# A change to a kernel

A Trainium2 kernel in raw Bass. Each change is traced through the code before it is run; then its result is given, and at the end why.

## The inputs

The reference program's inputs, by name, type and shape:

~~~text
L0_attn_x: float32 [16, 256, 128]
L0_attn_Wq: float32 [128, 128]
L0_attn_bq: float32 [128]
L0_attn_Wk: float32 [128, 128]
L0_attn_bk: float32 [128]
L0_attn_Wv: float32 [128, 128]
L0_attn_bv: float32 [128]
L0_attn_Wo: float32 [128, 128]
L0_attn_bo: float32 [128]
L0_attn_nrope_freq: float32 [1]
L0_ffn_W: float32 [128, 128]
L0_ffn_Wp: float32 [32, 128]
L0_ffn_bp: float32 [32]
L0_ffn_sim: float32 [32, 4]
L0_ffn_temp: float32 [1]
L0_ffn_Wd0: float32 [1, 128]
L0_ffn_Wu0: float32 [128, 1]
L0_ffn_Wd1: float32 [2, 128]
L0_ffn_Wu1: float32 [128, 2]
L0_ffn_Wd2: float32 [4, 128]
L0_ffn_Wu2: float32 [128, 4]
L0_ffn_Wd3: float32 [8, 128]
L0_ffn_Wu3: float32 [128, 8]
~~~

## The kernel

This version passes the check below. Parts that the changes do not touch are left out, as marked.

~~~python
import math
import numpy as np
import concourse.bass as bass
from concourse import mybir
from concourse.alu_op_type import AluOpType as ALU
from contextlib import ExitStack
F32 = mybir.dt.float32
BF16 = mybir.dt.bfloat16
F32R = mybir.dt.float32r
ACT = mybir.ActivationFunctionType
AX = mybir.AxisListType
B, T, E = 16, 256, 128
P = 128
HEADS, HD = 2, 64
ROT = 16
TILES = T // P
PAIRS = B // 2
PT = 2 * TILES
UNITS = 4
VW = E + 1
VT = HEADS * VW
STEPS = PAIRS + 4
RANKS = [1, 2, 4, 8]
EXPERTS = len(RANKS)
RANK = sum(RANKS)
FIRST = [sum(RANKS[:e]) for e in range(EXPERTS)]
PROJ = 32
RW = PROJ + 2 * RANK
ZW = RW + E
BANK = 512
ROWS = 4 * E + PROJ + 2
AT_BV, AT_BO, AT_BP, AT_TEMP, AT_FREQ = 2 * E, 3 * E, 4 * E, 4 * E + PROJ, 4 * E + PROJ + 1
QK_SCALE = HD ** -0.5
EPS = 1e-5
CLAMP_MAX = float(np.log(1.0 / 0.01))
BASE_SPAN, BASE_LOW = 3400.0, 8300.0
ANGLE_STEP = 2.0 * math.pi / (T - 1)
def layer(nc, x, w_attn, vectors, w_ffn, w_down, sim, out):
# ... lines 39 to 41 left out
    with ctx:
        def sb(name, shape, dt=F32):
            return ctx.enter_context(nc.sbuf_tensor(name, shape, dt))
        def bank(name, n=1):
            return ctx.enter_context(nc.psum_tensor(name, [P, n * BANK], F32))
        def sem(name):
            return ctx.enter_context(nc.semaphore(name))
        ident = sb("ident", [P, P])
        ident_r = sb("ident_r", [P, P], F32R)
        ones = sb("ones", [P, P])
        ones_bf = sb("ones_bf", [P, P], BF16)
        power = sb("power", [P, PT])
        eps, one = sb("eps", [P, PT]), sb("one", [P, PT])
# ... lines 55 to 67 left out
        wu_up = sb("wu_up", [P, PT, E], F32R)
        wu_low = sb("wu_low", [P, PT, E], F32R)
# ... lines 70 to 96 left out
        sq_z, var_z, rsz = sb("sq_z", [P, PT, E]), sb("var_z", [P, PT]), sb("rsz", [P, PT])
# ... lines 98 to 123 left out
        gated = sb("gated", [P, PT, 2, 16], F32R)
        gated_t = sb("gated_t", [P, P], F32R)
# ... lines 126 to 129 left out
        ps_m = bank("ps_m")
        ps_z = bank("ps_z", 2)
        ps_s = [ps_ss[:, 0:BANK], ps_ss[:, BANK:2 * BANK]]
        def z_tiles(n):
            two = ps_ss if last_pair(n) else ps_z
            return two[:, :].rearrange("p (k c) -> p k c", k=2)[:, :, 0:2 * ZW].rearrange("p k (t c) -> p k t c", t=2)
        def qkv_bank(n, t):
            return (ps_s[0], ps_s[1], ps_q, ps_m)[t] if isinstance(n, int) and n == 0 else ps_q
# ... lines 138 to 153 left out
        qkt_done, qkt_out = sem("qkt_done"), sem("qkt_out")
# ... lines 155 to 162 left out
        x2t_done, x2t_out = sem("x2t_done"), sem("x2t_out")
# ... lines 164 to 166 left out
        route_link, gated_ready = sem("route_link"), sem("gated_ready")
        dt_done, dt_out = sem("dt_done"), sem("dt_out")
        z_done, varz, eps_z, rstdz = sem("z_done"), sem("varz"), sem("eps_z"), sem("rstdz")
        out_ready = sem("out_ready")
        x2n_half, x2t_half_done, x2t_half, z_half, out_half = (
            sem("x2n_half"), sem("x2t_half_done"), sem("x2t_half"), sem("z_half"), sem("out_half"))
        def last_pair(n):
            return isinstance(n, int) and n == PAIRS - 1
        def on(s, lag):
            return not isinstance(s, int) or 0 <= s - lag < PAIRS
        def past(n, k):
            return not isinstance(n, int) or n >= k
        def rows(n, t=0, tiles=1):
            return bass.ds(n * (PT * E) + t * E, tiles * E)
        block = ctx.enter_context(nc.Block())
        @block.sync
        def _(sp):
# ... lines 184 to 189 left out
            with sp.Fori(0, PAIRS - 1) as n:
                sp.wait_ge(out_ready, n + 1)
                sp.dma_start(out_d[:, bass.ds(n * 2, 2), :],
                             x_all[:, bass.ds(n * (2 * T), 2 * T)].rearrange("p (b c) -> p b c", b=2)).then_inc(stored, 16)
# ... lines 194 to 198 left out
        def _(pool):
            pool.memset(ident[:, :], 0.0).then_inc(pool_consts, 1)
            pool.iota(pos[:, :], pattern=[[1, TILES]], base=0, channel_multiplier=TILES,
                      allow_small_or_imprecise_dtypes=True).then_inc(rope_link, 1)
            pool.iota(expo[:, :], pattern=[[1, ROT]], base=0, channel_multiplier=0,
                      allow_small_or_imprecise_dtypes=True).then_inc(rope_link, 1)
            pool.wait_ge(pool_consts, 1)
            pool.affine_select(out=ident[:, :], in_=ident[:, :], compare_op=ALU.not_equal, fill=1.0,
                               base=0, pattern=[[-1, P]], channel_multiplier=1).then_inc(pool_consts, 1)
            pool.wait_ge(pool_consts, 2)
            pool.tensor_copy(ident_r[:, :], ident[:, :]).then_inc(ident_ready, 1)
            pool.memset(one[:, :], 1.0).then_inc(pool_consts, 1)
            pool.memset(eps[:, :], EPS).then_inc(pool_consts, 1)
            pool.memset(power[:, :], -0.5).then_inc(pool_consts, 1)
            pool.memset(v_all[:, :].rearrange("p (t c) -> p t c", c=VW)[:, :, E:VW], 1.0).then_inc(pool_consts, 1)
            pool.memset(wu_raw[:, :, :, :], 0.0).then_inc(pool_consts, 1)
            pool.memset(gated[:, :, :, :].bitcast(F32), 0.0).then_inc(pool_consts, 1)
            pool.memset(wu_up[:, :, :].bitcast(F32), 0.0).then_inc(pool_consts, 1)
            pool.memset(wu_low[:, :, :].bitcast(F32), 0.0).then_inc(pool_consts, 1)
            def rope(n, b):
                pool.wait_ge(qkv_out, n * 4 + 2 * b + 2)
                g = qk[:, 2 * b:2 * b + 2, :, :].rearrange("p t g c -> p (t g) c")
                spatial = g[:, :, 2 * ROT:4 * ROT]
                swapped = spatial.rearrange("p g (h i) -> p g h i", h=2)[:, :, ::-1, :]
                pool.tensor_tensor(turn[:, b, :, :, :], swapped,
                                   sin_x[:, :, :, :, :].rearrange("p t g h i -> p (t g) h i"), ALU.mult).then_inc(rope_mid, 1)
                pool.wait_ge(rope_mid, n * 4 + 2 * b + 1)
                pool.tensor_tensor(spatial, spatial,
                                   cos_x[:, :, :, :, :].rearrange("p t g h i -> p (t g) (h i)"), ALU.mult).then_inc(rope_mid, 1)
                pool.wait_ge(rope_mid, n * 4 + 2 * b + 2)
                pool.tensor_tensor(spatial, spatial,
                                   turn[:, b, :, :, :].rearrange("p g h i -> p g (h i)"), ALU.add).then_inc(rope_done, 1)
            def norm_rows(n, mean, ve, rs, nm, var, link, done, shifted=None):
                pool.wait_ge(var, n + 1)
                pool.tensor_tensor(rs[:, :], ve[:, :], power[:, :], ALU.pow).then_inc(link, 1)
                pool.wait_ge(link, n + 1)
                last = pool.tensor_tensor(nm[:, :], mean[:, :], rs[:, :], ALU.mult)
                if shifted is not None:
                    last.then_inc(shifted, 1)
                    pool.wait_ge(shifted, n + 1)
                    last = pool.tensor_tensor(nm[:, :], nm[:, :], one[:, :], ALU.add)
                last.then_inc(done, 1)
            def inverse_lengths(n):
                pool.wait_ge(norm_ready, n + 1)
                pool.tensor_tensor(inv_norm[:, :], norm2[:, :], power[:, :], ALU.pow).then_inc(inv_norm_ready, 1)
            def step(s):
                before_last = last_pair(s - 2)
                if on(s, 0):
                    if past(s, 1):
                        pool.wait_ge(xn_ready, s)
                    norm_rows(s, mean1, ve1, rs1, nm1, var1, pool1, rstd1, unshifted1)
                if isinstance(s, int) and s == 0:
                    pool.wait_ge(rope_link, 6)
                    pool.tensor_tensor(inv_freq[:, :], freq_c[:, 3:4].to_broadcast([P, ROT]), expo[:, :], ALU.pow).then_inc(inv_ready, 1)
                if on(s, 3):
                    pool.wait_ge(vary, s - 2)
                    pool.tensor_tensor(var_y[:, :], var_y[:, :], eps[:, :], ALU.add).then_inc(eps_y, 1)
                    pool.wait_ge(eps_y, s - 2)
                    pool.tensor_tensor(rsy[:, :], var_y[:, :], power[:, :], ALU.pow).then_inc(rstdy, 1)
                    if last_pair(s - 3):
                        inverse_lengths(s - 4)
                if on(s, 1):
                    if isinstance(s, int) and s == 1:
                        pool.wait_ge(tables_ready, 4)
                    rope(s - 1, 0)
                if on(s, 3):
                    if past(s - 3, 1):
                        pool.wait_ge(x2n_ready, s - 3)
                    norm_rows(s - 3, mean2, ve2, rs2, nm2, var2, pool2, rstd2)
                if on(s, 4):
                    pool.wait_ge(varz, s - 3)
                    pool.tensor_tensor(var_z[:, :], var_z[:, :], eps[:, :], ALU.add).then_inc(eps_z, 1)
                    pool.wait_ge(eps_z, s - 3)
                    pool.tensor_tensor(rsz[:, :], var_z[:, :], power[:, :], ALU.pow).then_inc(rstdz, 1)
                if on(s, 1):
                    rope(s - 1, 1)
                if isinstance(s, int) and s == 1:
                    pool.wait_ge(post_link, 2)
                    pool.tensor_tensor(sim_n[:, :], sim_sq[:, :], power[0:PROJ, 0:EXPERTS], ALU.pow).then_inc(sim_norm, 1)
                if on(s, 3) and not before_last:
                    inverse_lengths(s - 3)
            pool.wait_ge(pool_consts, 5)
            for s in range(4):
                step(s)
            with pool.Fori(4, PAIRS) as s:
                step(s)
            for s in range(PAIRS, STEPS):
                step(s)
        @block.scalar
        def _(act):
            act.dma_start(vec[:, :], vectors.partition_broadcast(P)).then_inc(vec_loaded, 16)
            act.dma_start(ffn_raw[:, :], w_ffn).then_inc(ffn_loaded, 16)
            act.dma_start(down_raw[:, :], w_down).then_inc(ffn_loaded, 16)
            act.dma_start(sim_raw[:, :], sim).then_inc(ffn_loaded, 16)
            act.wait_ge(vec_loaded, 16)
            act.activation(freq_c[:, 1:2], vec[:, AT_FREQ:AT_FREQ + 1], ACT.Exp, scale=-1.0).then_inc(rope_link, 1)
            def exps(n, u):
                act.wait_ge(max_ready, n * 4 + u + 1)
                if past(n, 1):
                    act.wait_ge(pt_done, n * 4 + u - 3)
                for j in range(TILES):
                    last = act.activation(probs[:, u, j, :], ps_s[u % 2][:, j * T:(j + 1) * T], ACT.Exp,
                                          bias=neg_max[:, u, j:j + 1])
                last.then_inc(probs_ready, 1)
            def qkt(n, b):
                act.wait_ge(qkt_done, n * 2 + b + 1)
                if past(n, 1):
                    act.wait_ge(scores_done, n * 4 + 2 * b - 2)
                act.activation(qk_t[:, b, :, :], ps_m[:, :].rearrange("p (a t) -> p a t", a=2), ACT.Copy).then_inc(qkt_out, 1)
            def probs_turned(n, u):
                act.wait_ge(pt_done, n * 4 + u + 1)
                if past(n, 1):
                    act.wait_ge(pv_done, n * 4 + u - 3)
                act.activation(probs_t[:, u, :, :], ps_p[:, :].rearrange("p (a t) -> p a t", a=TILES), ACT.Copy).then_inc(pt_out, 1)
            def qkv(n, t):
                act.wait_ge(qkv_done, n * 4 + t + 1)
                if past(n, 1):
                    act.wait_ge(qkt_done, n * 2 + t // 2 - 1)
                act.activation(qk[:, t, :, :].rearrange("p g c -> p (g c)"), qkv_bank(n, t)[:, 0:2 * E], ACT.Copy)
                if isinstance(n, int) and n == 0 and t == 0:
                    act.wait_ge(pool_consts, 6)
                act.activation(v_all[:, bass.ds(n * (PT * VT) + t * VT, VT)].rearrange("p (h c) -> p h c", h=HEADS)[:, :, 0:E],
                               qkv_bank(n, t)[:, 2 * E:4 * E].rearrange("p (h c) -> p h c", h=HEADS), ACT.Copy).then_inc(qkv_out, 1)
            def normalise(n, half):
                if half == 0:
                    act.wait_ge(rstd1, n + 1)
                    if past(n, 1):
                        act.wait_ge(xt_done, n)
                for t in (2 * half, 2 * half + 1):
                    last = act.activation(xn[:, t, :], x_all[:, rows(n, t)], ACT.Identity,
                                          bias=nm1[:, t:t + 1], scale=rs1[:, t:t + 1])
                if half:
                    last.then_inc(xn_ready, 1)
            def variance(src, half, squares, var, done):
                for t in (2 * half, 2 * half + 1):
                    last = act.activation(squares[:, t, :], src(t), ACT.Square, scale=E ** -0.5, accum_out=var[:, t:t + 1])
                if half:
                    last.then_inc(done, 1)
            def variance_y(n, half):
                act.wait_ge(y_ready, n * 4 + 2 * half + 2)
                if past(n, 1) and half == 0:
                    act.wait_ge(rstdy, n)
                variance(lambda t: y_all[:, rows(n, t)], half, sq_y, var_y, vary)
            def variance_z(n, half):
                if half or not last_pair(n):
                    act.wait_ge(z_done, n + 1)
                else:
                    act.wait_ge(z_half, 1)
                if half == 0:
                    if past(n, 1):
                        act.wait_ge(rstdz, n)
                variance(lambda t: z_tiles(n)[:, t // 2, t % 2, RW:ZW], half, sq_z, var_z, varz)
            def rows_turned(src, dst, done):
                act.activation(dst[:, :, :].rearrange("p t c -> p (t c)"), src[:, :], ACT.Copy).then_inc(done, 1)
            def step(s):
                first = isinstance(s, int) and s == 0
                e, f, a, c, d = s, s - 1, s - 2, s - 3, s - 4
                E_, F_, A_, C_, D_ = on(s, 0), on(s, 1), on(s, 2), on(s, 3), on(s, 4)
                second = isinstance(s, int) and s == 1
                if E_ and not second:
                    normalise(e, 0)
                if F_:
                    qkv(f, 2)
                if D_:
                    variance_z(d, 0)
                    variance_z(d, 1)
                if A_:
                    probs_turned(a, 1)
                    exps(a, 2)
                if second:
                    normalise(e, 0)
                if E_:
                    normalise(e, 1)
                if F_:
                    qkv(f, 3)
                if A_:
                    probs_turned(a, 2)
                    exps(a, 3)
                if C_ and last_pair(c):
                    act.wait_ge(x2t_half_done, 1)
                    act.wait_ge(r_done, c)
                    act.activation(x2n_t[:, 0:2, :].rearrange("p t c -> p (t c)"), ps_q[:, 0:2 * P], ACT.Copy).then_inc(x2t_half, 1)
                    act.wait_ge(x2t_done, c + 1)
                    act.activation(x2n_t[:, 2:4, :].rearrange("p t c -> p (t c)"), ps_m[:, 0:2 * P], ACT.Copy).then_inc(x2t_out, 1)
                elif C_:
                    act.wait_ge(x2t_done, c + 1)
                    if past(c, 1):
# ... lines 386 to 391 left out
                if E_:
                    act.wait_ge(xt_done, e + 1)
                    if past(e, 1):
                        act.wait_ge(qkv_done, e * 4)
                    rows_turned(ps_q, xn_up, xt_out)
                if first:
                    act.wait_ge(rope_angles, 1)
                    act.activation(waves[:, :, :, :], angle[:, 2:4, :, :], ACT.Sin).then_inc(rope_waves, 1)
                if A_:
                    probs_turned(a, 3)
                if A_ and last_pair(a):
                    variance_y(a, 1)
                if C_:
                    act.wait_ge(r_done, c + 1)
                    if past(c, 1):
                        act.wait_ge(gated_ready, c)
                    act.activation(route[:, :, :].rearrange("p (k t) c -> p k t c", k=2), z_tiles(c)[:, :, :, PROJ:RW], ACT.Copy)
                    act.activation(proj_sq[:, :, :].rearrange("p (k t) c -> p k t c", k=2), z_tiles(c)[:, :, :, 0:PROJ],
                                   ACT.Square).then_inc(r_out, 1)
                if F_ and not second:
                    qkt(f, 0)
                if A_ and not last_pair(a):
                    variance_y(a, 1)
                if C_:
                    act.wait_ge(logits_ready, c + 1)
                    act.activation(expl[:, :, :], logit[:, :, :], ACT.Exp).then_inc(exps_ready, 1)
                if E_:
                    qkv(e, 0)
                if first:
                    act.wait_ge(heat_in, 1)
                    act.activation(heat[:, 0:1], heat[:, 1:2], ACT.Exp).then_inc(heat_ready, 1)
                if F_:
                    exps(f, 0)
                    qkt(f, 1)
                if E_:
                    qkv(e, 1)
                if C_:
                    act.wait_ge(dt_done, c + 1)
                    if past(c, 1):
                        act.wait_ge(z_done, c)
                    act.activation(gated_t[:, :], ps_m[:, 0:P], ACT.Copy).then_inc(dt_out, 1)
                if F_:
                    probs_turned(f, 0)
                    exps(f, 1)
            for s in range(4):
                step(s)
            with act.Fori(4, PAIRS) as s:
                step(s)
            for s in range(PAIRS, STEPS):
                step(s)
        @block.vector
        def _(dve):
            dve.memset(ones_bf[:, :], 1.0).then_inc(dve_consts, 1)
            dve.memset(ones[:, :], 1.0).then_inc(dve_consts, 1)
            dve.memset(bias_r[:, :, :].rearrange("p t c -> p (t c)").bitcast(F32), 0.0).then_inc(dve_consts, 1)
            for x_, r in enumerate(RANKS):
# ... lines 448 to 450 left out
            def link(ins, chain, least=0):
                links[chain] = max(links.get(chain, 0), least) + 1
                ins.then_inc(chain, 1)
                dve.wait_ge(chain, links[chain])
            def split(at, n, outs):
                b, r1, r2 = bias[:, at:at + n], part[:, 0, at:at + n], part[:, 1, at:at + n]
                hi, mid = part_bf[:, 0, at:at + n], part_bf[:, 1, at:at + n]
                link(dve.tensor_copy(hi, b), bias_link)
                link(dve.tensor_tensor(r1, b, hi, ALU.subtract), bias_link)
                link(dve.tensor_copy(mid, r1), bias_link)
                link(dve.tensor_tensor(r2, r1, mid, ALU.subtract), bias_link)
                for row, src in ((0, hi), (32, mid), (64, r2)):
                    last = dve.tensor_copy(outs(row), src if len(outs(row).shape) == 2
                                           else src.unsqueeze(1).to_broadcast([1, 2, n]))
                return last
            def tile_stats(src, stats, half):
                for t in (2 * half, 2 * half + 1):
                    last = dve.bn_stats(stats[:, t, :], src(t))
                return last
            def variance(n, stats, tmp, ve, link_, var, rstd, mean=None):
                gap, dev, gap2 = tmp[:, 0, :], tmp[:, 1, :], tmp[:, 2, :]
                if past(n, 1):
                    dve.wait_ge(rstd, n)
                dve.wait_ge(link_, n * 3 + 1)
                dve.tensor_tensor(gap, stats[:, :, 1], stats[:, :, 4], ALU.subtract).then_inc(link_, 1)
                dve.scalar_tensor_tensor(dev, stats[:, :, 2], EPS * E, stats[:, :, 5], ALU.add, ALU.add)
                dve.wait_ge(link_, n * 3 + 2)
                if mean is not None:
                    dve.scalar_tensor_tensor(mean[:, :], gap, -0.5, stats[:, :, 4], ALU.mult, ALU.subtract)
                dve.scalar_tensor_tensor(gap2, gap, 0.25, gap, ALU.mult, ALU.mult).then_inc(link_, 1)
                dve.wait_ge(link_, n * 3 + 3)
                dve.scalar_tensor_tensor(ve[:, :], dev, 1.0 / E, gap2, ALU.mult, ALU.add).then_inc(var, 1)
            def normalise(n):
                dve.wait_ge(rstd2, n + 1)
                if past(n, 1):
                    dve.wait_ge(x2t_done, n)
                for t in range(PT):
                    last = dve.tensor_scalar(x2n[:, t, :], x_all[:, rows(n, t)], rs2[:, t:t + 1], nm2[:, t:t + 1],
                                             ALU.mult, ALU.add)
                    if t == 1 and last_pair(n):
                        last.then_inc(x2n_half, 1)
                last.then_inc(x2n_ready, 1)
            def low_rows(n):
                dve.wait_ge(xt_out, n + 1)
                dve.tensor_tensor(xn_low[:, :, :].rearrange("p t c -> p (t c)"), ps_q[:, :],
                                  xn_up[:, :, :].rearrange("p t c -> p (t c)").bitcast(F32), ALU.subtract).then_inc(xt_low, 1)
            def row_max(n, u):
                dve.wait_ge(scores_done, n * 4 + u + 1)
                dve.tensor_reduce(neg_max[:, u, :], ps_s[u % 2][:, :].rearrange("p (j k) -> p j k", j=TILES),
                                  AX.X, ALU.max, negate=True).then_inc(max_ready, 1)
            def add_head(n, u):
                b, h = u // 2, u % 2
                dve.wait_ge(pv_done, n * 4 + u + 1)
                dve.reciprocal(den[:, :], ps_o[:, 0:TILES * VW].rearrange("p (j c) -> p j c", j=TILES)[:, :, E]).then_inc(den_ready, 1)
                dve.wait_ge(den_ready, n * 4 + u + 1)
                for j in range(TILES):
                    y = y_all[:, rows(n, 2 * b + j)]
                    last = dve.scalar_tensor_tensor(y, ps_o[:, j * VW:j * VW + E], den[:, j:j + 1],
                                                    bias_y[:, :] if h == 0 else y, ALU.mult, ALU.add)
                last.then_inc(y_ready, 1)
            def lengths(n):
                k = n * 11
                dve.wait_ge(r_out, n + 1)
                dve.tensor_reduce(norm2[:, :], proj_sq[:, :, :], AX.X, ALU.add).then_inc(route_link, 1)
                dve.tensor_reduce(top[:, :], route[:, :, RANK:2 * RANK], AX.X, ALU.max).then_inc(route_link, 1)
                dve.wait_ge(route_link, k + 1)
                dve.tensor_scalar(norm2[:, :], norm2[:, :], 1e-24, None, ALU.max).then_inc(norm_ready, 1)
# ... lines 518 to 527 left out
            def logits(n):
                dve.wait_ge(inv_norm_ready, n + 1)
                dve.tensor_tensor(logit[:, :, :], below[:, :, :],
                                  inv_norm[:, :].unsqueeze(2).to_broadcast([P, PT, RANK]), ALU.mult).then_inc(logits_ready, 1)
            def gates(n):
                k = n * 11 + 5
                dve.wait_ge(route_link, k)
                dve.tensor_tensor(key[:, :, :], key[:, :, :],
                                  key_top[:, :].unsqueeze(2).to_broadcast([P, PT, RANK]), ALU.is_equal).then_inc(route_link, 1)
                dve.wait_ge(exps_ready, n + 1)
                dve.tensor_tensor(expl[:, :, :], expl[:, :, :],
                                  share[:, :].unsqueeze(1).to_broadcast([P, PT, RANK]), ALU.mult).then_inc(route_link, 1)
                dve.wait_ge(route_link, k + 2)
                dve.tensor_reduce(total[:, :], expl[:, :, :], AX.X, ALU.add).then_inc(route_link, 1)
                dve.tensor_tensor(picked[:, :, :], key[:, :, :], route[:, :, 0:RANK], ALU.mult)
                dve.wait_ge(route_link, k + 3)
                dve.reciprocal(total[:, :], total[:, :]).then_inc(route_link, 1)
                dve.wait_ge(route_link, k + 4)
                dve.tensor_tensor(gate[:, :, :], picked[:, :, :],
                                  total[:, :].unsqueeze(2).to_broadcast([P, PT, RANK]), ALU.mult).then_inc(route_link, 1)
                if past(n, 1):
                    dve.wait_ge(dt_done, n)
                dve.wait_ge(route_link, k + 5)
                dve.tensor_copy(gated[:, :, 0, 0:RANK], gate[:, :, :]).then_inc(route_link, 1)
                dve.wait_ge(route_link, k + 6)
                dve.tensor_tensor(gated[:, :, 1, 0:RANK], gate[:, :, :], gated[:, :, 0, 0:RANK].bitcast(F32),
                                  ALU.subtract).then_inc(gated_ready, 1)
            def add_norm(n, half, src, rs):
                for t in (2 * half, 2 * half + 1):
                    last = dve.scalar_tensor_tensor(x_all[:, rows(n, t)], src(t), rs[:, t:t + 1],
                                                    x_all[:, rows(n, t)], ALU.mult, ALU.add)
                return last
            def later_weights(part):
                if part == 0:
                    dve.wait_ge(ffn_loaded, 48)
                    dve.wait_ge(pool_consts, 10)
                    dve.wait_ge(dve_consts, 3 + 2 * EXPERTS)
                    link(dve.tensor_tensor(sim_sq[:, :], sim_raw[:, :], sim_raw[:, :], ALU.mult), post_link)
                    dve.tensor_copy(wu_raw[:, :, :, 0:RANK].rearrange("p t h c -> p (t h) c"),
                                    ffn_raw[:, E:E + RANK].unsqueeze(1).to_broadcast([P, 2 * PT, RANK])).then_inc(post_dve, 1)
                    dve.wait_ge(post_mm, 1)
                    link(dve.tensor_scalar(sim_sq[:, :], ps_p[0:PROJ, P:P + EXPERTS], 1e-24, None, ALU.max), post_link)
                    dve.wait_ge(post_mm, 2)
                    link(dve.tensor_reduce(mean_w[:, 1:2], ps_z[:, 0:E], AX.X, ALU.add), post_link)
                    link(dve.tensor_scalar(mean_w[:, 1:2], mean_w[:, 1:2], 1.0 / E, None, ALU.mult), post_link)
                    dve.tensor_scalar(w_z[:, RW:ZW], ps_z[:, 0:E], mean_w[:, 1:2], None, ALU.subtract).then_inc(post_dve, 1)
                    dve.tensor_copy(w_z[:, 0:PROJ + RANK], ps_z[:, BANK:BANK + PROJ + RANK])
                    dve.tensor_copy(bp_t[:, :], ps_p[0:PROJ, 0:P]).then_inc(post_dve, 1)
                elif part == 1:
                    dve.wait_ge(post_mm, 3)
                    link(dve.tensor_reduce(mean_w[:, 2:3], ps_z[:, 0:E], AX.X, ALU.add), post_link)
                    link(dve.tensor_scalar(mean_w[:, 2:3], mean_w[:, 2:3], 1.0 / E, None, ALU.mult), post_link)
                    link(dve.tensor_scalar(wu_c[:, :], ps_z[:, 0:E], mean_w[:, 2:3], None, ALU.subtract), post_link)
                    for t in range(PT):
                        rr = slice(32 * t, 32 * t + 32)
                        last = dve.tensor_copy(wu_up[rr, t, :], wu_c[rr, :])
                    link(last, post_link)
                    for t in range(PT):
                        rr = slice(32 * t, 32 * t + 32)
                        last = dve.tensor_tensor(wu_low[rr, t, :], wu_c[rr, :], wu_up[rr, t, :].bitcast(F32), ALU.subtract)
                    last.then_inc(post_dve, 1)
                elif part == 2:
                    dve.wait_ge(sim_norm, 1)
                    dve.wait_ge(heat_ready, 1)
                    link(dve.tensor_tensor(sim_n[:, :], sim_raw[:, :], sim_n[:, :], ALU.mult), post_link)
                    for x_, r in enumerate(RANKS):
                        last = dve.tensor_scalar(sim_r[:, FIRST[x_]:FIRST[x_] + r], sim_n[:, x_:x_ + 1].to_broadcast([PROJ, r]),
                                                 heat[:, 0:1], None, ALU.mult)
                    last.then_inc(post_dve, 1)
                elif part == 3:
                    dve.wait_ge(post_mm, 4)
                    dve.tensor_copy(w_z[:, PROJ + RANK:RW], ps_z[:, BANK:BANK + RANK])
                    dve.tensor_copy(bias[:, PROJ + RANK:RW], ps_z[0:1, 0:RANK])
                    dve.tensor_copy(bias[:, 0:PROJ], vec[0:1, AT_BP:AT_BP + PROJ])
                    link(dve.memset(bias[:, PROJ:PROJ + RANK], 0.0), bias_link)
                    split(0, RW, lambda r: bias_r[r:r + 1, :, :]).then_inc(post_dve, 1)
            def step(s):
                third = isinstance(s, int) and s == 2
                e, f, a, c, d = s, s - 1, s - 2, s - 3, s - 4
                E_, F_, A_, C_, D_ = on(s, 0), on(s, 1), on(s, 2), on(s, 3), on(s, 4)
                def z(t):
                    return z_tiles(d)[:, t // 2, t % 2, RW:ZW]
                if E_:
                    if isinstance(s, int):
                        dve.wait_ge(x_loaded, (e + 1 if e < 3 else PAIRS) * 16)
                    tile_stats(lambda t: x_all[:, rows(e, t)], stats1, 0)
                    tile_stats(lambda t: x_all[:, rows(e, t)], stats1, 1).then_inc(link1, 1)
                if C_:
                    add_head(c, 2)
                if E_:
                    variance(e, stats1, tmp1, ve1, link1, var1, rstd1, mean1)
                if F_ and not (isinstance(f, int) and f == 0):
                    low_rows(f)
                if C_ and last_pair(c):
                    add_head(c, 3)
                if D_:
                    lengths(d)
                    keys(d)
                if C_ and not last_pair(c):
                    add_head(c, 3)
                if D_ and not last_pair(c):
                    logits(d)
                if A_:
                    row_max(a, 0)
                if third:
                    later_weights(1)
                if D_ and not last_pair(c):
                    gates(d)
                if A_:
                    row_max(a, 1)
                if C_:
                    dve.wait_ge(rstdy, c + 1)
                    add_norm(c, 0, lambda t: y_all[:, rows(c, t)], rsy)
                    add_norm(c, 1, lambda t: y_all[:, rows(c, t)], rsy).then_inc(x2_ready, 1)
                    if last_pair(c):
                        logits(d)
                    dve.wait_ge(x2_ready, c + 1)
                if A_:
                    row_max(a, 2)
                if third:
                    later_weights(2)
                if C_:
                    tile_stats(lambda t: x_all[:, rows(c, t)], stats2, 0)
                    tile_stats(lambda t: x_all[:, rows(c, t)], stats2, 1).then_inc(link2, 1)
                    variance(c, stats2, tmp2, ve2, link2, var2, rstd2, mean2)
                    if last_pair(c):
                        gates(d)
                if A_:
                    add_head(a, 0)
                    row_max(a, 3)
                if C_:
                    normalise(c)
                if A_:
                    add_head(a, 1)
                if third:
                    later_weights(3)
                if D_:
                    dve.wait_ge(rstdz, d + 1)
                    half = add_norm(d, 0, z, rsz)
                    if last_pair(d):
                        half.then_inc(out_half, 1)
                    add_norm(d, 1, z, rsz).then_inc(out_ready, 1)
            step(0)
            dve.wait_ge(rope_link, 3)
            links[rope_link] = 3
            link(dve.tensor_scalar(freq_c[:, 2:3], freq_c[:, 1:2], 1.0, None, ALU.add), rope_link)
            link(dve.reciprocal(freq_c[:, 2:3], freq_c[:, 2:3]), rope_link)
            dve.tensor_scalar(expo[:, :], expo[:, :], -1.0 / ROT, None, ALU.mult)
            link(dve.tensor_scalar(freq_c[:, 3:4], freq_c[:, 2:3], BASE_SPAN, BASE_LOW, ALU.mult, ALU.add), rope_link)
            dve.wait_ge(attn_loaded, 16)
            link(dve.tensor_reduce(mean_w[:, 0:1], w_raw[:, 3 * E:4 * E], AX.X, ALU.add), fold_link)
            link(dve.tensor_scalar(mean_w[:, 0:1], mean_w[:, 0:1], 1.0 / E, None, ALU.mult), fold_link)
            dve.tensor_scalar(wo_c[:, :], w_raw[:, 3 * E:4 * E], mean_w[:, 0:1], None, ALU.subtract)
            dve.wait_ge(fold_mm, 1)
            link(dve.tensor_reduce(mean_w[:, 4:5], ps_z[:, 0:P], AX.X, ALU.add), fold_link)
            link(dve.tensor_scalar(mean_w[:, 4:5], mean_w[:, 4:5], 1.0 / E, None, ALU.mult), fold_link)
            dve.tensor_scalar(turned[:, 0:P], ps_z[:, 0:P], mean_w[:, 4:5], None, ALU.subtract)
            dve.tensor_copy(turned[:, P:2 * P], ps_z[:, P:2 * P]).then_inc(fold_dve, 1)
            dve.wait_ge(fold_mm, 2)
            link(dve.tensor_tensor(w_qk[:, :], vec[:, 0:2 * E], ps_p[:, 0:2 * E], ALU.subtract), fold_link)
            link(dve.scalar_tensor_tensor(w_qk[:, :], w_qk[:, :], 1.0 / E, w_raw[:, 0:2 * E], ALU.mult, ALU.add), fold_link)
            dve.tensor_scalar(w_up[:, 0:E], w_qk[:, 0:E], QK_SCALE, None, ALU.mult)
            dve.tensor_copy(w_up[:, E:2 * E], w_qk[:, E:2 * E]).then_inc(w_up_ready, 1)
# ... lines 691 to 712 left out
            link(dve.tensor_tensor(angle[:, 0, :, :], angle[:, 1, :, :], angle[:, 2, :, :], ALU.max), rope_link)
            dve.tensor_scalar(angle[:, 3, :, :], angle[:, 0, :, :], -1.0, math.pi / 2, ALU.mult, ALU.add).then_inc(rope_angles, 1)
            step(1)
            dve.wait_ge(rope_waves, 1)
# ... lines 717 to 733 left out
        def _(pe):
            def scores(n, u):
                b, h = u // 2, u % 2
                r = slice(h * HD, (h + 1) * HD)
                pe.wait_ge(qkt_out, n * 2 + b + 1)
                if past(n, 1) or u >= 2:
                    pe.wait_ge(probs_ready, n * 4 + u - 1)
                for j in range(TILES):
                    last = pe.matmul(ps_s[u % 2][:, j * T:(j + 1) * T], qk_t[r, b, 0, j * P:(j + 1) * P],
                                     qk_t[r, b, 1, :], start=True, stop=True)
                last.then_inc(scores_done, 1)
            def turn_probs(n, u):
                pe.wait_ge(probs_ready, n * 4 + u + 1)
                if past(n, 1) or u >= 1:
                    pe.wait_ge(pt_out, n * 4 + u)
                for i in range(TILES):
                    for j in range(TILES):
                        last = pe.transpose(ps_p[:, i * T + j * P:i * T + (j + 1) * P],
                                            probs[:, u, j, i * P:(i + 1) * P], ident[:, :])
                last.then_inc(pt_done, 1)
# ... lines 754 to 764 left out
            def turn_qk(n, b):
                pe.wait_ge(rope_done, n * 2 + b + 1)
                for a in range(2):
                    for j in range(TILES):
                        last = pe.transpose(ps_m[:, a * T + j * P:a * T + (j + 1) * P],
                                            qk[:, 2 * b + j, 2 * a:2 * a + 2, :].rearrange("p g c -> p (g c)"), ident[:, :])
                last.then_inc(qkt_done, 1)
            def turn_rows(bank_, src, done):
                for t in range(PT):
                    last = pe.transpose(bank_[:, t * P:(t + 1) * P], src[:, t, :], ident[:, :])
                last.then_inc(done, 1)
            def project_qkv(n, t):
                if t == 0 or (isinstance(n, int) and n == 0):
                    pe.wait_ge(xt_low, n + 1)
                else:
                    pe.wait_ge(qkv_out, n * 4 + t)
                q = qkv_bank(n, t)
                pe.matmul(q[:, :], xn_low[:, t, :], w_up[:, :], start=True, stop=False)
                pe.matmul(q[:, :], xn_up[:, t, :], w_low[:, :], start=False, stop=False)
                pe.matmul(q[:, :], xn_up[:, t, :], w_up[:, :], start=False, stop=True).then_inc(qkv_done, 1)
            def later_weights(part):
                if part == 0:
                    pe.wait_ge(post_link, 1)
                    pe.wait_ge(front_ready, 1)
                    pe.matmul(ps_p[0:PROJ, P:P + EXPERTS], ones[0:PROJ, 0:PROJ], sim_sq[:, :], start=True, stop=True)
                    pe.transpose(ps_p[0:PROJ, 0:P], vec[:, AT_BP:AT_BP + PROJ], ident[:, :]).then_inc(post_mm, 1)
                    pe.wait_ge(ffn_loaded, 48)
                    pe.transpose(ps_z[:, 0:E], ffn_raw[:, 0:E], ident[:, :])
                    pe.transpose(ps_z[:, BANK:BANK + PROJ + RANK], down_raw[:, :],
                                 ident[0:PROJ + RANK, 0:PROJ + RANK]).then_inc(post_mm, 1)
                elif part == 1:
                    pe.wait_ge(post_dve, 3)
                    pe.transpose(ps_z[:, 0:E], wu_raw[:, :, :, :].rearrange("p t h c -> p (t h c)"), ident[:, :]).then_inc(post_mm, 1)
                else:
                    pe.wait_ge(post_dve, 5)
                    pe.matmul(ps_z[:, BANK:BANK + RANK], down_raw[0:PROJ, :], sim_r[:, :], start=True, stop=True)
                    pe.matmul(ps_z[:, 0:RANK], bp_t[:, :], sim_r[:, :], start=True, stop=True).then_inc(post_mm, 1)
            def step(s):
                first, second = isinstance(s, int) and s == 0, isinstance(s, int) and s == 1
                f, a, o, c = s, s - 1, s - 2, s - 3
                F_, A_, O_, C_ = on(s, 0), on(s, 1), on(s, 2), on(s, 3)
                if second:
                    pe.wait_ge(qkv_out, 4)
                    turn_qk(a, 0)
                if F_:
                    pe.wait_ge(xn_ready, f + 1)
                    if past(f, 1):
                        pe.wait_ge(qkv_out, f * 4)
                    turn_rows(ps_q, xn, xt_done)
                if second:
                    later_weights(1)
                if O_:
                    weigh(o, 2)
                    turn_probs(o, 3)
                    if last_pair(o):
                        weigh(o, 3)
                if C_:
                    if isinstance(s, int) and s == 3:
                        pe.wait_ge(post_dve, 6)
                    if last_pair(c):
                        pe.wait_ge(x2t_half, 1)
                    else:
                        pe.wait_ge(x2t_out, c + 1)
                        if past(c, 1):
                            pe.wait_ge(out_ready, c)
                    for k in range(2):
                        if last_pair(c) and k:
                            pe.wait_ge(x2t_out, c + 1)
                        pe.matmul(z_tiles(c)[:, k, :, 0:RW], ones_bf[:, :], bias_r[:, :, :], start=True, stop=False, skip_group_check=True)
                        for t in range(2):
# ... lines 835 to 837 left out
                if A_ and not second:
                    if C_:
                        pe.wait_ge(x2t_out, c + 1)
                    else:
                        pe.wait_ge(qkt_out, a * 2)
                    turn_qk(a, 0)
                if O_ and not last_pair(o):
                    weigh(o, 3)
                if first:
                    pe.wait_ge(front_ready, 1)
                if A_:
                    scores(a, 0)
                if F_:
                    project_qkv(f, 0)
                if A_:
                    pe.wait_ge(qkt_out, a * 2 + 1)
                    turn_qk(a, 1)
                    scores(a, 1)
                if F_:
                    project_qkv(f, 1)
                if A_:
                    if second:
                        pe.wait_ge(post_dve, 3)
                    turn_probs(a, 0)
                if C_:
                    pe.wait_ge(gated_ready, c + 1)
                    if A_:
                        pe.wait_ge(qkt_out, a * 2 + 2)
                    else:
                        pe.wait_ge(x2t_out, c + 1)
                    pe.transpose(ps_m[:, 0:P].bitcast(F32R), gated[:, :, :, :].rearrange("p t h c -> p (t h c)"),
                                 ident_r[:, :]).then_inc(dt_done, 1)
                if A_:
                    scores(a, 2)
                if C_:
                    pe.wait_ge(dt_out, c + 1)
                    for k in range(2):
                        for wu in (wu_up, wu_low):
                            last = pe.matmul(z_tiles(c)[:, k, :, RW:ZW], gated_t[:, :], wu[:, 2 * k:2 * k + 2, :],
                                             start=False, stop=True, skip_group_check=True)
                        if last_pair(c) and k == 0:
                            last.then_inc(z_half, 1)
                    last.then_inc(z_done, 1)
                if F_:
                    project_qkv(f, 2)
                if A_:
                    weigh(a, 0)
                    turn_probs(a, 1)
                if A_:
                    scores(a, 3)
                if F_:
                    project_qkv(f, 3)
                if first:
                    later_weights(0)
                if A_:
                    weigh(a, 1)
                    turn_probs(a, 2)
                if second:
                    later_weights(2)
                if O_ and last_pair(o):
                    for half, ready, count, to, done in ((0, x2n_half, 1, ps_q, x2t_half_done), (1, x2n_ready, PAIRS, ps_m, x2t_done)):
                        pe.wait_ge(ready, count)
                        if half:
                            pe.wait_ge(dt_out, c + 1)
                        else:
                            pe.wait_ge(qkv_out, 4 * PAIRS)
                        for t in range(2):
                            last = pe.transpose(to[:, t * P:(t + 1) * P], x2n[:, 2 * half + t, :], ident[:, :])
                        last.then_inc(done, 1)
                elif O_:
                    pe.wait_ge(x2n_ready, o + 1)
                    if C_:
                        pe.wait_ge(dt_out, c + 1)
                    elif A_:
                        pe.wait_ge(qkt_out, a * 2 + 2)
                    turn_rows(ps_m, x2n, x2t_done)
            pe.wait_ge(pool_consts, 2)
            pe.wait_ge(attn_loaded, 16)
            pe.transpose(ps_z[:, 0:P], w_raw[:, 2 * E:3 * E], ident[:, :])
            pe.wait_ge(vec_loaded, 16)
            pe.transpose(ps_z[:, P:2 * P], vec[:, AT_BV:AT_BV + E], ident[:, :]).then_inc(fold_mm, 1)
            pe.wait_ge(dve_consts, 2)
            pe.matmul(ps_p[:, 0:2 * E], ones[:, :], w_raw[:, 0:2 * E], start=True, stop=True).then_inc(fold_mm, 1)
            pe.wait_ge(fold_dve, 1)
            pe.matmul(ps_z[:, BANK:BANK + E], turned[0:HD, 0:P], wo_c[0:HD, :], start=True, stop=True)
            pe.matmul(ps_z[:, 0:E], turned[HD:2 * HD, 0:P], wo_c[HD:2 * HD, :], start=True, stop=True)
            pe.matmul(ps_o[:, 0:E], turned[:, P:2 * P], wo_c[:, :], start=True, stop=True).then_inc(fold_mm, 1)
            for s in range(4):
                step(s)
# ... lines 927 to 930 left out
def kernel(**inputs):
    import concourse.bacc as bacc
    from concourse.bass_utils import run_bass_kernel_spmd
    def attn(n):
        return np.asarray(inputs["L0_attn_" + n])
    def ffn(n):
        return np.asarray(inputs["L0_ffn_" + n])
# ... lines 938 to 946 left out
    args = [nc.dram_tensor(name, a.shape, mybir.dt.from_np(a.dtype), kind="ExternalInput").ap() for name, a in arrays.items()]
    out = nc.dram_tensor("out", (B, T, E), F32, kind="ExternalOutput").ap()
# ... lines 949 to 952 left out
~~~

## The check

Each version is built for the chip and then run in the instruction-level simulator with its race detector on. The run must end, and the outputs must be finite and agree with the reference within bounds. A version can fail by a data race, a semaphore race, a deadlock, NaN or inf, wrong values, a read of memory that it has not written, or a refusal by the build. The simulator fills memory that was never written with NaN and refuses most reads of bytes that still belong to an earlier tile.

## Change 1, to the kernel above

~~~diff
--- before.py
+++ after.py
@@ -241,6 +241,11 @@
             def inverse_lengths(n):
                 pool.wait_ge(norm_ready, n + 1)
                 pool.tensor_tensor(inv_norm[:, :], norm2[:, :], power[:, :], ALU.pow).then_inc(inv_norm_ready, 1)
+            def factors_z(n):
+                pool.wait_ge(varz, n + 1)
+                pool.tensor_tensor(var_z[:, :], var_z[:, :], eps[:, :], ALU.add).then_inc(eps_z, 1)
+                pool.wait_ge(eps_z, n + 1)
+                pool.tensor_tensor(rsz[:, :], var_z[:, :], power[:, :], ALU.pow).then_inc(rstdz, 1)
             def step(s):
                 before_last = last_pair(s - 2)
                 if on(s, 0):
@@ -265,11 +270,8 @@
                     if past(s - 3, 1):
                         pool.wait_ge(x2n_ready, s - 3)
                     norm_rows(s - 3, mean2, ve2, rs2, nm2, var2, pool2, rstd2)
-                if on(s, 4):
-                    pool.wait_ge(varz, s - 3)
-                    pool.tensor_tensor(var_z[:, :], var_z[:, :], eps[:, :], ALU.add).then_inc(eps_z, 1)
-                    pool.wait_ge(eps_z, s - 3)
-                    pool.tensor_tensor(rsz[:, :], var_z[:, :], power[:, :], ALU.pow).then_inc(rstdz, 1)
+                if on(s, 4) and not last_pair(s - 3):
+                    factors_z(s - 4)
                 if on(s, 1):
                     rope(s - 1, 1)
                 if isinstance(s, int) and s == 1:
@@ -277,6 +279,8 @@
                     pool.tensor_tensor(sim_n[:, :], sim_sq[:, :], power[0:PROJ, 0:EXPERTS], ALU.pow).then_inc(sim_norm, 1)
                 if on(s, 3) and not before_last:
                     inverse_lengths(s - 3)
+                if last_pair(s - 3):
+                    factors_z(s - 4)
             pool.wait_ge(pool_consts, 5)
             for s in range(4):
                 step(s)
@@ -350,6 +354,11 @@
                 variance(lambda t: z_tiles(n)[:, t // 2, t % 2, RW:ZW], half, sq_z, var_z, varz)
             def rows_turned(src, dst, done):
                 act.activation(dst[:, :, :].rearrange("p t c -> p (t c)"), src[:, :], ACT.Copy).then_inc(done, 1)
+            def gated_out(n):
+                act.wait_ge(dt_done, n + 1)
+                if past(n, 1):
+                    act.wait_ge(z_done, n)
+                act.activation(gated_t[:, :], ps_m[:, 0:P], ACT.Copy).then_inc(dt_out, 1)
             def step(s):
                 first = isinstance(s, int) and s == 0
                 e, f, a, c, d = s, s - 1, s - 2, s - 3, s - 4
@@ -359,7 +368,7 @@
                     normalise(e, 0)
                 if F_:
                     qkv(f, 2)
-                if D_:
+                if D_ and not last_pair(c):
                     variance_z(d, 0)
                     variance_z(d, 1)
                 if A_:
@@ -412,9 +421,14 @@
                     qkt(f, 0)
                 if A_ and not last_pair(a):
                     variance_y(a, 1)
+                if last_pair(c):
+                    gated_out(d)
                 if C_:
                     act.wait_ge(logits_ready, c + 1)
                     act.activation(expl[:, :, :], logit[:, :, :], ACT.Exp).then_inc(exps_ready, 1)
+                if last_pair(c):
+                    variance_z(d, 0)
+                    variance_z(d, 1)
                 if E_:
                     qkv(e, 0)
                 if first:
@@ -425,11 +439,8 @@
                     qkt(f, 1)
                 if E_:
                     qkv(e, 1)
-                if C_:
-                    act.wait_ge(dt_done, c + 1)
-                    if past(c, 1):
-                        act.wait_ge(z_done, c)
-                    act.activation(gated_t[:, :], ps_m[:, 0:P], ACT.Copy).then_inc(dt_out, 1)
+                if C_ and not last_pair(a):
+                    gated_out(c)
                 if F_:
                     probs_turned(f, 0)
                     exps(f, 1)
@@ -601,12 +612,18 @@
                     dve.tensor_copy(bias[:, 0:PROJ], vec[0:1, AT_BP:AT_BP + PROJ])
                     link(dve.memset(bias[:, PROJ:PROJ + RANK], 0.0), bias_link)
                     split(0, RW, lambda r: bias_r[r:r + 1, :, :]).then_inc(post_dve, 1)
+            def residual(n):
+                dve.wait_ge(rstdz, n + 1)
+                for half in range(2):
+                    last = add_norm(n, half, lambda t: z_tiles(n)[:, t // 2, t % 2, RW:ZW], rsz)
+                    if half:
+                        last.then_inc(out_ready, 1)
+                    elif last_pair(n):
+                        last.then_inc(out_half, 1)
             def step(s):
                 third = isinstance(s, int) and s == 2
                 e, f, a, c, d = s, s - 1, s - 2, s - 3, s - 4
                 E_, F_, A_, C_, D_ = on(s, 0), on(s, 1), on(s, 2), on(s, 3), on(s, 4)
-                def z(t):
-                    return z_tiles(d)[:, t // 2, t % 2, RW:ZW]
                 if E_:
                     if isinstance(s, int):
                         dve.wait_ge(x_loaded, (e + 1 if e < 3 else PAIRS) * 16)
@@ -650,23 +667,21 @@
                     tile_stats(lambda t: x_all[:, rows(c, t)], stats2, 0)
                     tile_stats(lambda t: x_all[:, rows(c, t)], stats2, 1).then_inc(link2, 1)
                     variance(c, stats2, tmp2, ve2, link2, var2, rstd2, mean2)
-                    if last_pair(c):
-                        gates(d)
                 if A_:
                     add_head(a, 0)
                     row_max(a, 3)
                 if C_:
                     normalise(c)
+                    if last_pair(c):
+                        gates(d)
                 if A_:
                     add_head(a, 1)
                 if third:
                     later_weights(3)
-                if D_:
-                    dve.wait_ge(rstdz, d + 1)
-                    half = add_norm(d, 0, z, rsz)
-                    if last_pair(d):
-                        half.then_inc(out_half, 1)
-                    add_norm(d, 1, z, rsz).then_inc(out_ready, 1)
+                if last_pair(d):
+                    residual(d - 1)
+                if D_ and not last_pair(c):
+                    residual(d)
             step(0)
             dve.wait_ge(rope_link, 3)
             links[rope_link] = 3
@@ -799,6 +814,20 @@
                     pe.wait_ge(post_dve, 5)
                     pe.matmul(ps_z[:, BANK:BANK + RANK], down_raw[0:PROJ, :], sim_r[:, :], start=True, stop=True)
                     pe.matmul(ps_z[:, 0:RANK], bp_t[:, :], sim_r[:, :], start=True, stop=True).then_inc(post_mm, 1)
+            def turn_gated(n, bank_free):
+                pe.wait_ge(gated_ready, n + 1)
+                pe.wait_ge(*bank_free)
+                pe.transpose(ps_m[:, 0:P].bitcast(F32R), gated[:, :, :, :].rearrange("p t h c -> p (t h c)"),
+                             ident_r[:, :]).then_inc(dt_done, 1)
+            def low_rank(n):
+                pe.wait_ge(dt_out, n + 1)
+                for k in range(2):
+                    for wu in (wu_up, wu_low):
+                        last = pe.matmul(z_tiles(n)[:, k, :, RW:ZW], gated_t[:, :], wu[:, 2 * k:2 * k + 2, :],
+                                         start=False, stop=True, skip_group_check=True)
+                    if last_pair(n) and k == 0:
+                        last.then_inc(z_half, 1)
+                last.then_inc(z_done, 1)
             def step(s):
                 first, second = isinstance(s, int) and s == 0, isinstance(s, int) and s == 1
                 f, a, o, c = s, s - 1, s - 2, s - 3
@@ -859,25 +888,15 @@
                     if second:
                         pe.wait_ge(post_dve, 3)
                     turn_probs(a, 0)
-                if C_:
-                    pe.wait_ge(gated_ready, c + 1)
-                    if A_:
-                        pe.wait_ge(qkt_out, a * 2 + 2)
-                    else:
-                        pe.wait_ge(x2t_out, c + 1)
-                    pe.transpose(ps_m[:, 0:P].bitcast(F32R), gated[:, :, :, :].rearrange("p t h c -> p (t h c)"),
-                                 ident_r[:, :]).then_inc(dt_done, 1)
+                if last_pair(c):
+                    turn_gated(c - 1, (x2t_out, c + 1))
+                    low_rank(c - 1)
+                if C_ and not last_pair(o):
+                    turn_gated(c, (qkt_out, a * 2 + 2) if A_ else (x2t_out, c + 1))
                 if A_:
                     scores(a, 2)
-                if C_:
-                    pe.wait_ge(dt_out, c + 1)
-                    for k in range(2):
-                        for wu in (wu_up, wu_low):
-                            last = pe.matmul(z_tiles(c)[:, k, :, RW:ZW], gated_t[:, :], wu[:, 2 * k:2 * k + 2, :],
-                                             start=False, stop=True, skip_group_check=True)
-                        if last_pair(c) and k == 0:
-                            last.then_inc(z_half, 1)
-                    last.then_inc(z_done, 1)
+                if C_ and not last_pair(o):
+                    low_rank(c)
                 if F_:
                     project_qkv(f, 2)
                 if A_:
@@ -898,7 +917,7 @@
                     for half, ready, count, to, done in ((0, x2n_half, 1, ps_q, x2t_half_done), (1, x2n_ready, PAIRS, ps_m, x2t_done)):
                         pe.wait_ge(ready, count)
                         if half:
-                            pe.wait_ge(dt_out, c + 1)
+                            pe.wait_ge(x2t_out, c + 1)
                         else:
                             pe.wait_ge(qkv_out, 4 * PAIRS)
                         for t in range(2):
~~~

### Trace

1. Hunks in diff order.
- Pool: `factors_z(n)` wraps the old four lines (`varz`, `eps_z`, `rstdz`, `var_z`, `rsz`). It runs in place unless `last_pair(s - 3)`; in that step it follows `inverse_lengths(s - 3)`.
- ACT: `gated_out(n)` wraps the copy `ps_m` to `gated_t` (`dt_done`, `z_done`, `dt_out`). `variance_z` of d is skipped early when `last_pair(c)` and placed after the expl activation. `gated_out(d)` is added when `last_pair(c)`; `gated_out(c)` is skipped when `last_pair(a)`.
- DVE: `residual(n)` wraps the final add (`rstdz`, `rsz`, `out_half`, `out_ready`). `gates(d)` for last c moves behind `normalise(c)`. `residual` is skipped at last c; `residual(d - 1)` is added at last d.
- PE: `turn_gated` and `low_rank` wrap old code; the pair before last goes from step 9 to step 10. The second x2 half now waits on `x2t_out` instead of `dt_out`.

2. Which trips change? PAIRS = 8, STEPS = 12. `last_pair` is true only for an integer 7. ACT, DVE and Pool have c = s-3 and d = s-4, so last c is s = 10 and last d is s = 11. On PE, last o is s = 9 and last c is s = 10. In a Fori the index is not an int, so steps 4 to 7 keep the old order, as do 0 to 3 and 8. Pair 6 is the one moved. Symbolic trips close on `isinstance(n, int)`.

3. PE step 9, c = 6. `turn_gated(6)` and `low_rank(6)` are gone, with their waits on `gated_ready` 7, `x2t_out` 7 and `dt_out` 7. At its end, half 1 waits `x2n_ready` 8 and `x2t_out` c+1 = 7, then writes `ps_m`. Is `ps_m` free? Its last content is `turn_rows(ps_m, x2n, x2t_done)` of pair 6 from step 8, read by the ACT copy that ends at `x2t_out` 7 (that copy is partly in left-out lines). `turn_qk` ended with a = 7 in step 8. The new wait is the matching one.

4. PE step 10, c = 7. It waits `x2t_half` 1 and `x2t_out` 8 and starts z of pair 7 in `ps_ss`. Then come `turn_gated(6, (x2t_out, 8))`, `low_rank(6)`, `turn_gated(7, (x2t_out, 8))`, `low_rank(7)`. Does the second transpose overwrite `ps_m` before ACT has read the first? `low_rank(6)` executes `pe.wait_ge(dt_out, n + 1)`, i.e. 7, in between. That closes it.

5. Does `low_rank(6)` still accumulate? It writes `z_tiles(6)` = `ps_z` with `start=False`. Pair 7 uses `two = ps_ss if last_pair(n) else ps_z`, and the transposes go to `ps_m` and `ps_q`. The Trainium skill's PSUM page says a first matmul clears bits only in its own bank and quadrants, so pair 6's bits remain.

6. Deadlock, step 10. DVE: `add_norm(7)`, `logits(6)` giving `logits_ready` 7, stats, `normalise(7)`, then `gates(6)`, which waits `exps_ready` 7 (ACT step 9 needs only `logits_ready` 7) and `dt_done` 6. It gives `gated_ready` 7.
ACT step 10: `x2t_half`, `x2t_out` 8, `r_done` 8, `gated_ready` 7, r_out 8, then `gated_out(6)`: `dt_done` 7 from PE, `z_done` 6. This gives `dt_out` 7, so PE runs `low_rank(6)` and reaches `z_done` 7.
ACT then waits `logits_ready` 8, which needs DVE step 11 `lengths(7)` (r_out 8) and Pool's `inverse_lengths(7)`. Pool in step 10 executes that before `factors_z(6)`, so it is not held by `varz` 7. DVE has no `rstdz` wait before `logits(7)`. No cycle here.

7. Rest of the order. ACT: `exps_ready` 8, `variance_z(6)` (`z_done` 7, `rstdz` 6), `varz` 7, then `gated_out(7)` (`dt_done` 8, `z_done` 7). DVE: `gates(7)` gives `gated_ready` 8, then `residual(6)` waits `rstdz` 7, which Pool's `factors_z(6)` gives. PE: `dt_done` 8, `dt_out` 8, `z_half`, `z_done` 8. ACT step 11: `variance_z(7)` on `z_half` 1, `rstdz` 7, `z_done` 8; `varz` 8. Pool: `factors_z(7)`; DVE: `residual(7)`. Everything ends, and each counter rises once per pair as before.

8. Shared buffers with one copy: `route` and `proj_sq`. ACT writes pair 7 after `act.wait_ge(gated_ready, c)` = 7, which follows all reads in `gates(6)`. `expl` for pair 7 follows `logits_ready` 8, later in DVE order than `gates(6)`. `gated_t` of pair 7 waits `z_done` 7. `gated` of pair 7 waits `dt_done` 7. `var_z` of pair 7 waits `rstdz` 7. All of these have their own waits.

9. `rsz` is also one buffer, `sb("rsz", [P, PT, E])`'s neighbour of shape [P, PT]: in the source, `rsz = sb("rsz", [P, PT])`. Writer: Pool, `pool.tensor_tensor(rsz[:, :], var_z[:, :], power[:, :], ALU.pow)`. Reader: DVE `add_norm(..., rsz)` through `rs[:, t:t + 1]`. What makes Pool's write for pair n+1 wait for DVE's read for pair n? In `factors_z` Pool waits only `varz` n+2 and `eps_z` n+2; neither is a DVE semaphore. The order must come through a chain or an earlier wait.
Correction of the first sentence: the quoted [P, PT, E] shape belongs to `sq_z`; `rsz` is [P, PT].

10. Old chain, middle trip: `residual` part of pair n at the end of DVE step n+4, then `gates(n+1)` in step n+5, whose `gated_ready` n+2 leads to `dt_done`, `dt_out`, `z_done` n+2, `varz` n+2, then Pool. The DVE read sits ahead of `gates` in the queue; the Trainium skill calls VectorE's queue strict FIFO, and `gated_ready` is raised by an instruction behind several same-engine waits. For pair 6 the old text had its add at the end of step 10 and `gates(7)` in step 11: ordered likewise.

11. New order for pair 6. DVE step 11 runs `gates(7)` first, then `if last_pair(d): residual(d - 1)`. So `gated_ready` 8 is raised before the reads of `rsz` for pair 6. Pool's write for pair 7 follows `varz` 8, which follows ACT `variance_z(7)`, which needs `rstdz` 7, `z_half` and `z_done` 8. `z_done` 8 goes back to `gated_ready` 8, ahead of the reads. `rstdz` 7 is Pool's own signal that also starts `residual(6)`; it comes before the reads too.

12. Is there another edge from `residual(6)`? It increments `out_ready` to 7. Printed waits on `out_ready`: SP's store loop, and PE's `pe.wait_ge(out_ready, c)`, which is on the `else` branch of `last_pair(c)` and so not taken at c = 7; its last value is 6. Pool never waits on it, ACT neither. The left-out ACT lines are off in step 11. Thus Pool's pow for pair 7 and DVE's four reads of `rsz` for pair 6 are unordered. In time, DVE probably gets there first, since ACT must run four Square passes in between, but nothing enforces it: a write-after-read race on SBUF.

13. Remaining: PSUM banks in step 11. `residual(6)` reads `ps_z` while ACT reads `ps_ss`; PE's `low_rank(7)` writes `ps_ss`, one bank per k, with `z_half` after k = 0 and `z_done` after k = 1. ACT's `variance_z(6)` on `ps_z` is before `rstdz` 7. No bank conflict. Operands are old ones, and no Pool instruction touches PSUM.

14. Weighing. No deadlock and no stale PSUM value was found. The one fault is the lost order on `rsz` between `residual(6)` and `factors_z(7)`, present on every schedule as a missing edge. The forecast is that the race detector reports it.

Verdict before the run: it fails with a data race (chance of passing: 9 in 100).

### Result

The version failed with a data race.

~~~text
RaceCondition: Single-core race (core 0)
WRITE(rsz) without proper synchronization with prior op READ(rsz) which is DVE instruction #572, but this WRITE is only synchronized with DVE instructions through #571.
Prior Instruction I-1672 : DVE TensorScalarPtr wait:S[rstdz]>=7 out=[dt.float32@x_all_set+3072:[[4096, 128], [1, 128]]] in=[dt.float32@ps_z_set+62:[[1024, 128], [1, 128]], dt.float32@rsz_set:[[4, 128], [1, 1]], dt.float32@x_all_set+3072:[[4096, 128], [1, 128]]] op0=AluOpType.mult reverse0=False op1=AluOpType.add reverse1=False apply_transpose=False is_tensor_scalar_addr=False is_scalar_tensor_tensor=True is_tensor_tensor_scan=False negate_second_output=False 
Current Instruction I-322 :  PL TensorTensor wait:S[eps_z]>=8 out=[dt.float32@rsz_set:[[4, 128], [1, 4]]] in=[dt.float32@var_z_set:[[4, 128], [1, 4]], dt.float32@power_set:[[4, 128], [1, 4]]] op=AluOpType.pow  update:S[rstdz]++1
~~~

## Trying a fix

Steps 11 and 12 found it. The read waits for `rstdz` 7 at `x_all` offset 3072 = 6 * 512, `residual(6)`; the write waits for `eps_z` 8, `factors_z(7)`. DVE #571 is ordered, #572 is not. Pool needs a wait on `out_ready` 7; returning the add before `gates(7)` would undo the reordering.

~~~diff
--- before.py
+++ after.py
@@ -245,4 +245,6 @@
                 pool.wait_ge(varz, n + 1)
                 pool.tensor_tensor(var_z[:, :], var_z[:, :], eps[:, :], ALU.add).then_inc(eps_z, 1)
+                if last_pair(n):
+                    pool.wait_ge(out_ready, n)
                 pool.wait_ge(eps_z, n + 1)
                 pool.tensor_tensor(rsz[:, :], var_z[:, :], power[:, :], ALU.pow).then_inc(rstdz, 1)
~~~

`out_ready` 7 is raised by the last of the four adds of `residual(6)`, so Pool's write for pair 7 follows every read. That residual needs only `rstdz` 7 from Pool's step 10 and `gates(7)`, so no cycle forms. The increment to 8 needs `rstdz` 8 and so follows the new wait. Earlier pairs keep the order through `gated_ready`. The left-out lines and a second, hidden race are the remaining risk. Chance of passing: 90 in 100.

The patched version passed the check.

The pass confirms that the wait closes the reported race and that no deadlock or second race shows in the simulator; the patched version was not run on a chip. The patch cures the fault. The write covers all of `rsz`, so waiting for the last add is no more order than needed. Another place to mend is DVE's step 11, with `residual(d - 1)` between `logits(d)` and `gates(d)`. That takes back the swap of the add and `gates(7)`, but not the rest of the change. Ahead of `logits(d)` the add would deadlock, since ACT's `variance_z(6)` stands behind the wait for `logits_ready` 8. No run tested either place.

## Why change 1 failed

The rule is the code's own: where one buffer serves all pairs, some semaphore path must lead from the last read of one pair to the write of the next. Before the change the queue position of the final add, ahead of the next pair's `gates`, supplied that path. The Trainium skill's architecture page says engines synchronise only through semaphores, so a chip could be harmed as well (not run on one).

The trace in hindsight. Steps 11 and 12 decided it: they found the reads behind the signal that starts the chain to Pool, and no waiter in Pool for the one signal that follows them.

Step 9 gives `rsz` the shape in `sb("rsz", [P, PT, E])` and corrects itself: the printed line has [P, PT].

The patched version passed with one added wait and everything else the same, so the deadlock and PSUM questions of steps 6, 7 and 13 are settled for the simulator. Steps 3 and 12 touched left-out ACT lines, without the verdict resting on them.

To carry over. When a consumer is moved later past another instruction of its engine, list each single-copy buffer it reads and check that some wait on the way to the next write still follows the read; here `rsz` had been protected by the old order of the final add before the next pair's `gates`.
